# Placement of the rounded layer-0 hidden tiles `h_hi` and `h_lo` within the SBUF overlay map of the fused two-layer kernel

A Trainium2 kernel in raw Bass, reviewed for correctness before it was run.

## The reference

~~~python
import numpy as np
import jax
import jax.numpy as jnp
def _softmax(x, axis=-1):
    return jax.nn.softmax(x, axis=axis)
def _gelu(x):
    return jax.nn.gelu(x, approximate=True)
def _silu(x):
    return jax.nn.silu(x)
def _sigmoid(x):
    return jax.nn.sigmoid(x)
def _layernorm(x, axis=-1, eps=1e-05):
    m = jnp.mean(x, axis=axis, keepdims=True)
    v = jnp.var(x, axis=axis, keepdims=True)
    return (x - m) / jnp.sqrt(v + eps)
def _scatter_add(tgt, idx, src, axis=0):
    return tgt.at[idx].add(src)
def _segment_sum(src, seg, n):
    return jax.ops.segment_sum(src, seg, n)
kernel_name = 'mk_prb_d2_jaxref_r8_1374e3'
def setup_inputs(seed: int=0):
    np.random.seed(seed)
    _w = jnp.asarray
    def _L0_attn_setup():
        import jax, jax.numpy as jnp
        import numpy as np
        DIM = 128
        HEADS = 16
        HEAD_DIM = DIM // HEADS
        ROPE_BASE = 500000.0
        SCALE = HEAD_DIM ** (-0.5)
        def _rope_cos_sin(T, dtype=jnp.float32):
            inv_freq = 1.0 / ROPE_BASE ** (jnp.arange(0, HEAD_DIM, 2, dtype=jnp.float32) / HEAD_DIM)
            t = jnp.arange(T, dtype=jnp.float32)
            freqs = t[:, None] * inv_freq[None, :]
            emb = jnp.concatenate([freqs, freqs], axis=-1)
            return (jnp.cos(emb).astype(dtype), jnp.sin(emb).astype(dtype))
        def _rotate_half(x):
            x1, x2 = jnp.split(x, 2, axis=-1)
            return jnp.concatenate([-x2, x1], axis=-1)
        def _apply_rope(x, cos, sin):
            return x * cos + _rotate_half(x) * sin
        key = jax.random.key(seed)
        k1, k2, k3 = jax.random.split(key, 3)
        B, T = (4, 512)
        x = jax.random.normal(k1, (B, T, DIM), dtype=jnp.float32)
        W_qkv = jax.random.normal(k2, (DIM, 3 * DIM), dtype=jnp.float32) * DIM ** (-0.5)
        W_out = jax.random.normal(k3, (DIM, DIM), dtype=jnp.float32) * DIM ** (-0.5)
        return {'x': x, 'W_qkv': W_qkv, 'W_out': W_out}
    _L0_attn_in = _L0_attn_setup()
    def _L0_ffn_setup():
        import jax, jax.numpy as jnp
        import numpy as np
        H = 128
        I = 64
        E = 64
        G = 8
        TOPK_GROUP = 4
        K = 8
        I_SH = 128
        SCALE = 2.5
        def _route(x, router_w, e_bias):
            T = x.shape[0]
            scores = jax.nn.sigmoid(x.astype(jnp.float32) @ router_w.T.astype(jnp.float32))
            sfc = jax.lax.stop_gradient(scores) + e_bias[None, :]
            group_scores = jax.lax.top_k(sfc.reshape(T, G, E // G), 2)[0].sum(-1)
            _, gidx = jax.lax.top_k(group_scores, TOPK_GROUP)
            gmask = jax.nn.one_hot(gidx, G, dtype=sfc.dtype).sum(1)
            smask = jnp.repeat(gmask, E // G, axis=1)
            masked = jnp.where(smask > 0, sfc, 0.0)
            _, topk_idx = jax.lax.top_k(masked, K)
            w = jnp.take_along_axis(scores, topk_idx, axis=1)
            w = w / (w.sum(-1, keepdims=True) + 1e-20)
            return (topk_idx, w * SCALE)
        key = jax.random.key(seed)
        ks = jax.random.split(key, 9)
        s = 0.02
        return {'hidden_states': jax.random.normal(ks[0], (2, 128, H), jnp.float32), 'router_w': jax.random.normal(ks[1], (E, H), jnp.float32) * s, 'e_bias': jnp.zeros((E,), jnp.float32), 'Wg': jax.random.normal(ks[2], (E, H, I), jnp.float32) * s, 'Wu': jax.random.normal(ks[3], (E, H, I), jnp.float32) * s, 'Wd': jax.random.normal(ks[4], (E, I, H), jnp.float32) * s, 'SWg': jax.random.normal(ks[5], (H, I_SH), jnp.float32) * s, 'SWu': jax.random.normal(ks[6], (H, I_SH), jnp.float32) * s, 'SWd': jax.random.normal(ks[7], (I_SH, H), jnp.float32) * s}
    _L0_ffn_in = _L0_ffn_setup()
    def _L1_attn_setup():
        import jax, jax.numpy as jnp
        import numpy as np
        WINDOW = 4
        TOPK = 8
        key = jax.random.key(seed)
        ks = jax.random.split(key, 14)
        B, N, D = (4, 256, 128)
        s = 0.02
        w = lambda k_, shp: jax.random.normal(k_, shp, jnp.float32) * s
        return {'mu': jax.random.normal(ks[0], (B, N, D), jnp.float32), 'Wq': w(ks[1], (D, D)), 'bq': jnp.zeros((D,), jnp.float32), 'Wk': w(ks[2], (D, D)), 'bk': jnp.zeros((D,), jnp.float32), 'Wv': w(ks[3], (D, D)), 'bv': jnp.zeros((D,), jnp.float32), 'Wm1': w(ks[4], (2 * D, D)), 'bm1': jnp.zeros((D,), jnp.float32), 'Wm2': w(ks[5], (D, D)), 'bm2': jnp.zeros((D,), jnp.float32), 'Wo': w(ks[6], (2 * D, D)), 'bo': jnp.zeros((D,), jnp.float32)}
    _L1_attn_in = _L1_attn_setup()
    def _L1_ffn_setup():
        import jax, jax.numpy as jnp
        import numpy as np
        DIM = 128
        N_EXPERTS = 8
        D_FF = 256
        TOP_K = 2
        key = jax.random.key(seed)
        ks = jax.random.split(key, 5)
        s = 0.02
        return {'x': jax.random.normal(ks[0], (2, 256, DIM), dtype=jnp.float32), 'gate_w': jax.random.normal(ks[1], (N_EXPERTS, DIM), dtype=jnp.float32) * s, 'w1': jax.random.normal(ks[2], (N_EXPERTS, D_FF, DIM), dtype=jnp.float32) * s, 'w2': jax.random.normal(ks[3], (N_EXPERTS, DIM, D_FF), dtype=jnp.float32) * s, 'w3': jax.random.normal(ks[4], (N_EXPERTS, D_FF, DIM), dtype=jnp.float32) * s}
    _L1_ffn_in = _L1_ffn_setup()
    _d = {'L0_attn_x': _L0_attn_in['x'], 'L0_attn_W_qkv': _L0_attn_in['W_qkv'], 'L0_attn_W_out': _L0_attn_in['W_out'], 'L0_ffn_router_w': _L0_ffn_in['router_w'], 'L0_ffn_e_bias': _L0_ffn_in['e_bias'], 'L0_ffn_Wg': _L0_ffn_in['Wg'], 'L0_ffn_Wu': _L0_ffn_in['Wu'], 'L0_ffn_Wd': _L0_ffn_in['Wd'], 'L0_ffn_SWg': _L0_ffn_in['SWg'], 'L0_ffn_SWu': _L0_ffn_in['SWu'], 'L0_ffn_SWd': _L0_ffn_in['SWd'], 'L1_attn_Wq': _L1_attn_in['Wq'], 'L1_attn_bq': _L1_attn_in['bq'], 'L1_attn_Wk': _L1_attn_in['Wk'], 'L1_attn_bk': _L1_attn_in['bk'], 'L1_attn_Wv': _L1_attn_in['Wv'], 'L1_attn_bv': _L1_attn_in['bv'], 'L1_attn_Wm1': _L1_attn_in['Wm1'], 'L1_attn_bm1': _L1_attn_in['bm1'], 'L1_attn_Wm2': _L1_attn_in['Wm2'], 'L1_attn_bm2': _L1_attn_in['bm2'], 'L1_attn_Wo': _L1_attn_in['Wo'], 'L1_attn_bo': _L1_attn_in['bo'], 'L1_ffn_gate_w': _L1_ffn_in['gate_w'], 'L1_ffn_w1': _L1_ffn_in['w1'], 'L1_ffn_w2': _L1_ffn_in['w2'], 'L1_ffn_w3': _L1_ffn_in['w3']}
    _x0 = _d['L0_attn_x']
    _d['L0_attn_x'] = jax.random.normal(jax.random.fold_in(jax.random.key(seed), 1), (32, 256, 128), dtype=_x0.dtype)
    del _x0
    return _d
def reference(L0_attn_x, L0_attn_W_qkv, L0_attn_W_out, L0_ffn_router_w, L0_ffn_e_bias, L0_ffn_Wg, L0_ffn_Wu, L0_ffn_Wd, L0_ffn_SWg, L0_ffn_SWu, L0_ffn_SWd, L1_attn_Wq, L1_attn_bq, L1_attn_Wk, L1_attn_bk, L1_attn_Wv, L1_attn_bv, L1_attn_Wm1, L1_attn_bm1, L1_attn_Wm2, L1_attn_bm2, L1_attn_Wo, L1_attn_bo, L1_ffn_gate_w, L1_ffn_w1, L1_ffn_w2, L1_ffn_w3):
    def _L0_attn_ref(x, W_qkv, W_out):
        import jax, jax.numpy as jnp
        import numpy as np
        DIM = 128
        HEADS = 16
        HEAD_DIM = DIM // HEADS
        ROPE_BASE = 500000.0
        SCALE = HEAD_DIM ** (-0.5)
        def _rope_cos_sin(T, dtype=jnp.float32):
            inv_freq = 1.0 / ROPE_BASE ** (jnp.arange(0, HEAD_DIM, 2, dtype=jnp.float32) / HEAD_DIM)
            t = jnp.arange(T, dtype=jnp.float32)
            freqs = t[:, None] * inv_freq[None, :]
            emb = jnp.concatenate([freqs, freqs], axis=-1)
            return (jnp.cos(emb).astype(dtype), jnp.sin(emb).astype(dtype))
        def _rotate_half(x):
            x1, x2 = jnp.split(x, 2, axis=-1)
            return jnp.concatenate([-x2, x1], axis=-1)
        def _apply_rope(x, cos, sin):
            return x * cos + _rotate_half(x) * sin
        B, T, D = x.shape
        H, hd = (HEADS, HEAD_DIM)
        qkv = (x @ W_qkv).reshape(B, T, 3, H, hd).transpose(2, 0, 3, 1, 4)
        q, k, v = (qkv[0], qkv[1], qkv[2])
        cos, sin = _rope_cos_sin(T, q.dtype)
        q = _apply_rope(q, cos, sin)
        k = _apply_rope(k, cos, sin)
        q_feat = jax.nn.elu(q * SCALE) + 1.0
        k_feat = jax.nn.elu(k) + 1.0
        kv = jnp.einsum('bhtd,bhtv->bhdv', k_feat, v)
        k_sum = k_feat.sum(axis=2)
        denom = jnp.maximum(jnp.einsum('bhtd,bhd->bht', q_feat, k_sum), 1e-06)
        out = jnp.einsum('bhtd,bhdv->bhtv', q_feat, kv) / denom[..., None]
        out = out.transpose(0, 2, 1, 3).reshape(B, T, D)
        return out @ W_out
    def _L0_ffn_ref(hidden_states, router_w, e_bias, Wg, Wu, Wd, SWg, SWu, SWd):
        import jax, jax.numpy as jnp
        import numpy as np
        H = 128
        I = 64
        E = 64
        G = 8
        TOPK_GROUP = 4
        K = 8
        I_SH = 128
        SCALE = 2.5
        def _route(x, router_w, e_bias):
            T = x.shape[0]
            scores = jax.nn.sigmoid(x.astype(jnp.float32) @ router_w.T.astype(jnp.float32))
            sfc = jax.lax.stop_gradient(scores) + e_bias[None, :]
            group_scores = jax.lax.top_k(sfc.reshape(T, G, E // G), 2)[0].sum(-1)
            _, gidx = jax.lax.top_k(group_scores, TOPK_GROUP)
            gmask = jax.nn.one_hot(gidx, G, dtype=sfc.dtype).sum(1)
            smask = jnp.repeat(gmask, E // G, axis=1)
            masked = jnp.where(smask > 0, sfc, 0.0)
            _, topk_idx = jax.lax.top_k(masked, K)
            w = jnp.take_along_axis(scores, topk_idx, axis=1)
            w = w / (w.sum(-1, keepdims=True) + 1e-20)
            return (topk_idx, w * SCALE)
        orig_shape = hidden_states.shape
        x = hidden_states.reshape(-1, orig_shape[-1])
        T = x.shape[0]
        topk_idx, topk_w = _route(x, router_w, e_bias)
        coef = jnp.zeros((T, E), topk_w.dtype).at[jnp.arange(T)[:, None], topk_idx].add(topk_w)
        g = jnp.einsum('th,ehi->tei', x, Wg)
        u = jnp.einsum('th,ehi->tei', x, Wu)
        h = jax.nn.silu(g) * u * coef[:, :, None]
        moe_out = jnp.einsum('tei,eih->th', h, Wd)
        shared = jax.nn.silu(x @ SWg) * (x @ SWu) @ SWd
        return (moe_out + shared).reshape(orig_shape)
    def _L1_attn_ref(mu, Wq, bq, Wk, bk, Wv, bv, Wm1, bm1, Wm2, bm2, Wo, bo):
        import jax, jax.numpy as jnp
        import numpy as np
        WINDOW = 4
        TOPK = 8
        B, N, D = mu.shape
        padded = jnp.pad(mu, ((0, 0), (WINDOW, 0), (0, 0)))
        neighbors = jnp.stack([padded[:, WINDOW - w:WINDOW - w + N, :] for w in range(1, WINDOW + 1)], axis=2)
        self_exp = jnp.broadcast_to(mu[:, :, None, :], neighbors.shape)
        h = jnp.concatenate([self_exp, neighbors], axis=-1)
        h = jax.nn.silu(h @ Wm1 + bm1) @ Wm2 + bm2
        local_msgs = h.mean(axis=2)
        q = mu @ Wq + bq
        k = mu @ Wk + bk
        v = mu @ Wv + bv
        scores = jnp.einsum('bnd,bmd->bnm', q, k) / np.sqrt(D).astype(np.float32)
        causal_mask = jnp.triu(jnp.ones((N, N), dtype=bool), k=1)
        scores = jnp.where(causal_mask[None], -jnp.inf, scores)
        if N > TOPK:
            topk_v, topk_i = jax.lax.top_k(scores, TOPK)
            bi = jnp.arange(B)[:, None, None]
            ni = jnp.arange(N)[None, :, None]
            sparse = jnp.full_like(scores, -jnp.inf).at[bi, ni, topk_i].set(topk_v)
            attn = jax.nn.softmax(sparse, axis=-1)
        else:
            attn = jax.nn.softmax(scores, axis=-1)
        glob = jnp.einsum('bnm,bmd->bnd', attn, v)
        return jnp.concatenate([local_msgs, glob], axis=-1) @ Wo + bo
    def _L1_ffn_ref(x, gate_w, w1, w2, w3):
        import jax, jax.numpy as jnp
        import numpy as np
        DIM = 128
        N_EXPERTS = 8
        D_FF = 256
        TOP_K = 2
        orig_shape = x.shape
        xf = x.reshape(-1, orig_shape[-1])
        scores = jnp.einsum('td,ed->te', xf, gate_w)
        probs = jax.nn.softmax(scores.astype(jnp.float32), axis=-1)
        weights, idx = jax.lax.top_k(probs, TOP_K)
        weights = weights / jnp.sum(weights, axis=-1, keepdims=True)
        weights = weights.astype(x.dtype)
        x1 = jax.nn.silu(jnp.einsum('td,efd->tef', xf, w1))
        x3 = jnp.einsum('td,efd->tef', xf, w3)
        out_all = jnp.einsum('tef,edf->ted', x1 * x3, w2)
        expert_outs = jnp.take_along_axis(out_all, idx[:, :, None], axis=1)
        result = jnp.einsum('tkd,tk->td', expert_outs, weights)
        return result.reshape(orig_shape)
    x = L0_attn_x
    xn = _layernorm(x, axis=-1)
    x = x + _L0_attn_ref(xn, L0_attn_W_qkv, L0_attn_W_out) + _L0_ffn_ref(xn, L0_ffn_router_w, L0_ffn_e_bias, L0_ffn_Wg, L0_ffn_Wu, L0_ffn_Wd, L0_ffn_SWg, L0_ffn_SWu, L0_ffn_SWd)
    xn = _layernorm(x, axis=-1)
    x = x + _L1_attn_ref(xn, L1_attn_Wq, L1_attn_bq, L1_attn_Wk, L1_attn_bk, L1_attn_Wv, L1_attn_bv, L1_attn_Wm1, L1_attn_bm1, L1_attn_Wm2, L1_attn_bm2, L1_attn_Wo, L1_attn_bo) + _L1_ffn_ref(xn, L1_ffn_gate_w, L1_ffn_w1, L1_ffn_w2, L1_ffn_w3)
    return x
_drawn_inputs = setup_inputs
def setup_inputs(seed=0):
    import zlib
    import numpy as np
    out = dict(_drawn_inputs(seed))
    spreads = {'L0_ffn_e_bias': (0.0, 0.8),
     'L1_attn_bq': (0.0, 2.0),
     'L1_attn_bk': (0.0, 2.0),
     'L1_attn_bv': (0.0, 2.0),
     'L1_attn_bm1': (0.0, 2.0),
     'L1_attn_bm2': (0.0, 1.984),
     'L1_attn_bo': (0.0, 0.55)}
    factors = {'L0_ffn_router_w': 8.0,
     'L0_ffn_Wg': 8.0,
     'L0_ffn_Wu': 8.0,
     'L0_ffn_Wd': 8.0,
     'L0_ffn_SWg': 8.0,
     'L0_ffn_SWu': 8.0,
     'L0_ffn_SWd': 8.0,
     'L1_attn_Wq': 23.64,
     'L1_attn_Wk': 19.575,
     'L1_attn_Wv': 16.81,
     'L1_attn_Wm1': 8.0,
     'L1_attn_Wm2': 7.825,
     'L1_ffn_gate_w': 8.0,
     'L1_ffn_w1': 8.0,
     'L1_ffn_w2': 8.0,
     'L1_ffn_w3': 8.0}
    for name, (base, spread) in spreads.items():
        noise = np.random.default_rng([zlib.crc32(name.encode()), seed]).standard_normal(out[name].shape)
        drawn = base * np.exp(spread * noise) if base else spread * noise
        out[name] = jnp.asarray(drawn.astype(out[name].dtype))
    for name, factor in factors.items():
        out[name] = (out[name] * factor).astype(out[name].dtype)
    return out
~~~

## The kernel before

This version passed the check below.

Parts that the change does not touch are left out, as marked.

~~~python
from contextlib import ExitStack
import concourse.bass as bass
import numpy as np
from concourse import mybir
FP32 = mybir.dt.float32
FP32R = mybir.dt.float32r
INT32 = mybir.dt.int32
ALU = mybir.AluOpType
ACT = mybir.ActivationFunctionType
AX = mybir.AxisListType.X
P = 128
SEQ = 256
TOKENS = 32 * SEQ
CHUNK = 512
ROWS = CHUNK // P
SEQS = CHUNK // SEQ
CHUNKS = TOKENS // CHUNK
HEADS, HEAD = 16, 8
ROPE_BASE = 500000.0
EXPERTS0, FF0, GROUPS0, TOP_GROUPS0, TOP0, SCALE0 = 64, 64, 8, 4, 8, 2.5
EXPERTS1, FF1, TOP1 = 8, 256, 2
WINDOW, TOP_KEYS = 4, 8
PAIRS0 = EXPERTS0 * FF0 // P
TILES0 = PAIRS0 + 1
HALVES1 = FF1 // P
PARTS1 = EXPERTS1 * HALVES1
FAR = -1.0e30
CHOSEN = -5.0e29
EPS_LN, EPS_DEN, EPS_W = 1e-5, 1e-6, 1e-20
KEYS = [(0, P), (P, SEQ)]
KEYCOLS = P + SEQ
STAGES_W = 10
DOWN_PART = 8
RING = 4
LAG0, LAG1 = 4, 3
TILES_UNDER_XS, TILES_UNDER_XST, TILES_UNDER_WEIGHTS = 8, 12, 22
HBUFS = 5
HI_BUFS, LO_BUFS, SPLIT_LATE = 1, 1, 3
COEF_TILES = 4
COEF_RING = 3
COEF_LOADS = PAIRS0 // COEF_TILES
TILES = CHUNKS * TILES0
SPARSE = CHUNKS - 1
SPARE1 = EXPERTS1 - 1
BLOCKS1 = TOP1 * SPARSE + SPARE1
REGION = SPARSE * CHUNK
SLOTS = EXPERTS1 * REGION + SPARE1 * CHUNK
SPARSE_UNITS = BLOCKS1 * HALVES1
UNITS1 = SPARSE_UNITS + PARTS1
STEPS = TILES + UNITS1 + 8
ROW1 = P + 2
COMBINE = UNITS1 - 3
COMBINED = STEPS - TILES - COMBINE
KEY0 = 1 << 17
BUFS1 = 5
XPLACES = 8
XBUFS = 3
YRING = 7
ATTENTION0 = [(1, "keys0"), (2, "k_rope"), (4, "q"), (5, "q_copy"), (6, "k_min"), (8, "q_cos"), (9, "q_sin"), (10, "q_min"),
              (12, "feat_exp"), (13, "q_feat"), (14, "k_feat"), (16, "kvsum"), (17, "kvmask"), (19, "num0"), (20, "num1"), (20, "mix0"),
              (24, "mix1"), (26, "mixT")]
FINISH0 = [(4, "yT"), (5, "y_add")]
ROUTE0 = [(0, "stats0"), (2, "norm0"), (4, "xT0"), (5, "x_lo0"), (8, "vr0"), (8, "vr1"), (9, "score"),
          (18, "choice"), (18, "pair4"), (19, "pair2"), (20, "pair1"), (21, "gtop"), (22, "gstrike"), (23, "groups"), (24, "top8"),
          (25, "strike"), (26, "weigh"), (28, "coefT")]
ROUTE0_SECOND = [(at + 2 if at < 10 else at + 1 if at < 14 else at, what) for at, what in ROUTE0]
ROUTE1 = [(5, "stats1"), (7, "norm1"), (8, "xT1"), (9, "x_lo1"), (10, "vl0"), (10, "vl1"), (11, "top1"), (12, "gate_exp"), (23, "softmax"), (30, "select"),
          (31, "prefix"), (39, "rank"), (40, "key"), (41, "first2"), (42, "slot"), (43, "send0"), (45, "send1"), (47, "send2"), (48, "send3"),
          (49, "send4"), (51, "send5"), (53, "send6"), (54, "send7")]
ROUTE1_THEN = [(at, what) for at, what in ROUTE1 if not what.startswith("send")] + [(43 + n, f"send{n}") for n in range(TOP1 * ROWS)]
ROUTE1_LAST = [(5, "stats1"), (7, "norm1"), (8, "xT1"), (9, "x_lo1"), (10, "vl0"), (10, "vl1"), (11, "top1"), (12, "gate_exp"), (14, "softmax"), (15, "select"),
               (16, "prefix"), (17, "rank"), (18, "key"), (19, "first2"), (20, "slot"), (20, "table"), (21, "send0"), (21, "send1"), (22, "send2"), (22, "send3"),
               (23, "send4"), (23, "send5"), (24, "send6"), (24, "send7")]
ROUTE1_DENSE = [(5, "stats1"), (7, "norm1"), (8, "xT1"), (9, "x_lo1"), (10, "vl0"), (10, "vl1"), (11, "top1"), (12, "gate_exp"), (23, "softmax"), (28, "select"),
                (30, "gates"), (33, "gatesT")]
ATTENTION1 = [(10, "q1"), (11, "v1"), (12, "s0"), (13, "s0_mask"), (13, "s1"), (14, "s1_mask"), (15, "top"), (16, "strike0"), (17, "strike1"),
              (18, "attend_exp"), (21, "sum0"), (22, "sum1"), (23, "p0"), (23, "near"), (24, "p1"), (24, "self"), (25, "add1"), (26, "hear1"), (26, "mixa"),
              (26, "add2"), (27, "hear2"), (27, "mixa_add"), (27, "add3"), (28, "hear3"), (28, "add4"), (29, "hear4"), (32, "mixl"), (32, "mixl_add")]
LATE1 = [(3, "near"), (3, "self"), (4, "mixa"), (4, "add1"), (5, "hear1"), (5, "mixa_add"), (5, "add2"), (6, "hear2"), (6, "add3"), (7, "hear3"),
         (7, "add4"), (8, "hear4"), (10, "mixl"), (11, "mixl_add")]
ATTENTION1_UNITS = [(at if what == "v1" else at + 2, what) for at, what in ATTENTION1 if what not in [late for _, late in LATE1]]
ATTENTION1_UNITS += [(SPARSE_UNITS + at, what) for at, what in LATE1]
PREP1 = [(28, "w1"), (29, "fold"), (30, "fold_lo"), (31, "zero")]
FIRST_ROWS = [(-5, "xsT", 0), (-4, "xs_lo", 0), (-3, "xsT", 1), (-2, "xs_lo", 1)]
PROLOGUE = ["stats0", "norm0", "split", "split", "xT0", "split", "x_lo0", "split", "vr0", "vr1", "split", "score", "split", "gate0", "gate1", "q", "q_copy",
            "choice", "pair4", "pair2", "pair1", "gtop", "gstrike", "groups", "top8", "strike", "weigh", "keys0",
            "coefT", "up0", "up1", "split", "split", "k_rope", "split", "k_min", "split"]
TILES_FIRST = 2
SPLITS_BEFORE = PROLOGUE.count("split")
SPLITS_FROM = 4
SPLITS1_FIRST, SPLITS1_EACH = 2, 2
SPLITS1 = [(14, "part0"), (16, "part1")]
EARLY0 = [(1, "q_cos"), (1, "q_sin"), (2, "q_min"), (5, "feat_exp"), (7, "q_feat"), (8, "k_feat"), (10, "kvsum"), (11, "kvmask"), (12, "num0"), (13, "num1"), (13, "mix0"),
          (14, "mix1"), (16, "mixT")]
TAKES = {"xT0": "x_lo0", "vr0": "score", "vr1": "score", "coefT": "coefT", "keys0": "keys0",
         "q": "q_copy", "kvsum": "kvmask", "num0": "mix0", "num1": "mix1", "mixT": "mixT", "yT": "y_add", "fold": "fold_lo",
         "xT1": "x_lo1", "vl0": "v1", "vl1": "v1", "rank": "key", "q1": "q1", "s0": "s0_mask", "s1": "s1_mask", "p0": "p0",
         "p1": "p1", "near": "near", "self": "add4", "mixa": "mixa_add", "mixl": "mixl_add", "xsT": "xs_lo", "ysT": "ys",
         "gatesT": "gatesT"}
def splits1(c):
    return SPLITS1_FIRST <= c < SPLITS1_FIRST + PARTS1 // SPLITS1_EACH
def make_plan():
    plan = [[] for _ in range(STEPS)]
    prologue = []
    n = 0
    for what in PROLOGUE:
        if what == "split":
            prologue.append((what, n))
            n += 1
        else:
            prologue.append((what, 0))
    for g in range(TILES):
        c, j = divmod(g, TILES0)
        steps = [(FINISH0, c - 1)] if c > 0 else []
        steps += [(ATTENTION0 if c > 0 else EARLY0, c)]
        steps += [(ROUTE0 if c > 0 else ROUTE0_SECOND, c + 1)] if c + 1 < CHUNKS else []
        steps += [(ROUTE1 if c < SPARSE else ROUTE1_LAST, c - 1), (ATTENTION1, c - 1)] if c > 0 else [(PREP1, 0)]
        steps += [(SPLITS1, c)] if splits1(c) else []
        plan[g] += [(what, c - 2) for at, what in (ROUTE1 if c < SPARSE else ROUTE1_THEN) if at == j + TILES0 and c > 1]
        plan[g] += [(what, key) for table, key in steps for at, what in table if at == j]
        if c == 0 and SPLITS_FROM <= g < TILES0 + SPLITS_FROM - SPLITS_BEFORE:
            plan[g].append(("split", g - SPLITS_FROM + SPLITS_BEFORE))
    for at, what, key in FIRST_ROWS:
        plan[TILES + at].append((what, key))
    for u, steps in enumerate(plan[TILES:]):
        t, f = divmod(u, HALVES1)
        if f == 0 and 3 <= t < BLOCKS1 + 3:
            steps += [("ys", t - 3)] + [(f"put{r}", t - 3) for r in range(ROWS)]
        if t + 2 < BLOCKS1:
            steps.append(("xs_lo" if f else "xsT", t + 2))
        if f == 1 and 2 <= t < BLOCKS1 + 2:
            steps.append(("ysT", t - 2))
        steps += [(what, CHUNKS - 1) for table in (FINISH0, ROUTE1_DENSE, ATTENTION1_UNITS) for at, what in table if at == u]
        steps += [("combine", c) for c in range(COMBINED) if u == COMBINE + c]
        steps += [(what, BLOCKS1) for at, what in ((3, "ysT"), (4, "last")) if u == UNITS1 - 1 + at]
    used, count, held, free = {}, [0, 0, 0], {}, [0, 1, 2]
    for g, steps in enumerate([prologue] + plan):
        for what, key in steps:
            if what in TAKES:
                assert free, (g - 1 - TILES, what, key, held)
                b = free.pop(0)
                used[what, key] = (b, count[b])
                count[b] += 1
                held.setdefault((TAKES[what], key), []).append(b)
            free += held.pop((what, key), [])
    return prologue, plan, used
def build_program(nc, x, ffn_w, att0_w, att0_f, att0_c, e_bias, att1_w, att1_f, att1_b, att1_c, common_c, out):
    ctx = ExitStack()
    with ctx:
        def sb(name, shape, dtype=FP32, within=ctx):
            return within.enter_context(nc.sbuf_tensor(name, [P] + list(shape), dtype))
        def sem(name):
            return ctx.enter_context(nc.semaphore(name))
        def dram(name, shape, dtype=FP32):
            return nc.dram_tensor(name, tuple(shape), dtype, kind="Internal").ap()
        slots_x = dram("slots_x", [SLOTS, ROW1])
        y_kept = dram("y_kept", [TOP1 * TOKENS + BLOCKS1 * CHUNK, P])
        x1_kept = dram("x1_kept", [CHUNKS, CHUNK, P])
        coef_kept = dram("coef_kept", [CHUNKS, EXPERTS0, CHUNK])
        gates_kept = dram("gates_kept", [EXPERTS1, CHUNK])
        w_kept = dram("w_kept", [PARTS1, P, 2 * 2 * P])
        xres = sb("xres", [RING, ROWS, P])
        xnT = sb("xnT", [2, 2, CHUNK], FP32R)
        xnT1 = sb("xnT1", [2, CHUNK], FP32R)
        coef = sb("coef", [ROWS, EXPERTS0])
        coefT = sb("coefT", [CHUNK // 2])
        coef_b = sb("coef_b", [COEF_RING, COEF_TILES, CHUNK])
        silu_h = sb("silu_h", [HBUFS, CHUNK])
        h_hi = sb("h_hi", [HI_BUFS, CHUNK], FP32R)
        h_lo = sb("h_lo", [LO_BUFS, CHUNK], FP32R)
        yT = sb("yT", [CHUNK])
        rows0 = sb("rows0", [CHUNK])
        rows1 = sb("rows1", [2, ROWS, ROW1])
        empty = sb("empty", [ROWS, ROW1])
        mix_a = sb("mix_a", [CHUNK])
        k_low = mix_a
        common = sb("common", [3 * P + 8 + 16 + 64 + BLOCKS1 + ROWS])
        ident, neg_before, neg_ones = common[:, 0:P], common[:, P:2 * P], common[:, 2 * P:3 * P]
        region0, steps16, upto8, numbers, row_of = (common[:, 3 * P + a:3 * P + b] for a, b in (
            (0, 8), (8, 24), (24, 88), (88, 88 + BLOCKS1), (88 + BLOCKS1, 88 + BLOCKS1 + ROWS)))
        w_out = sb("w_out", [P])
        stats = sb("stats", [2, ROWS, 6])
        mean_var = sb("mean_var", [2, ROWS, 2])
        rstd = sb("rstd", [2, ROWS])
        shift = sb("shift", [2, ROWS])
        minus_half = sb("minus_half", [ROWS])
        c0 = sb("att0_const", [P + 4 * SEQ + HEADS])
        same_head = c0[:, 0:P]
        cosq, sinq, cosk, sink = (c0[:, P + n * SEQ:P + (n + 1) * SEQ] for n in range(4))
        head_of = c0[:, P + 4 * SEQ:]
        w0 = sb("w0", [2, P], FP32R)
        w_kvr = sb("w_kvr", [2 * P + EXPERTS0])
        x_plain = sb("x_plain", [CHUNK])
        bias0 = sb("bias0", [EXPERTS0])
        kf = sb("kf", [CHUNK])
        qf = sb("qf", [CHUNK])
        q_turned = sb("q_turned", [CHUNK])
        tmp0 = sb("tmp0", [CHUNK])
        mix_rows = tmp0
        v0 = sb("v0", [2, ROWS, P + 1])
        kv = sb("kv", [SEQS, P + HEADS])
        den_inv = sb("den_inv", [ROWS * HEADS])
        score0 = sb("score0", [ROWS * EXPERTS0])
        sfc = sb("sfc", [ROWS * EXPERTS0])
        struck = sb("struck", [ROWS * EXPERTS0])
        hi4, lo4 = (struck[:, n * P:(n + 1) * P].rearrange("p (g e) -> p g e", e=4) for n in range(2))
        hi2, mi2, lo2 = (coef[:, n].rearrange("p (g e) -> p g e", e=2) for n in range(3))
        g_a = sb("g_a", [ROWS, GROUPS0])
        g_top = sb("g_top", [ROWS, 8])
        g_four = sb("g_four", [ROWS, 8])
        g_m = sb("g_m", [ROWS, GROUPS0])
        best0 = sb("best0", [ROWS, 8])
        wsum0 = sb("wsum0", [ROWS])
        causal = sb("causal", [KEYCOLS])
        w1 = sb("w1", [2, 3 * P], FP32R)
        w_vl = sb("w_vl", [P + EXPERTS1 + 2])
        w_local = sb("w_local", [P])
        b1 = sb("b1", [6])
        b_q, b_k, b_v, b_m1, b_m2, b_o = (b1[:, n:n + 1] for n in range(6))
        b_qk, b_qb = b_q, b_k
        q_key_bias = sb("q_key_bias", [ROWS])
        best1 = sb("best1", [ROWS, 8])
        top_neg = sb("top_neg", [ROWS])
        psum1 = sb("psum1", [ROWS])
        gate = sb("gate", [ROWS, EXPERTS1])
        gtop = sb("gtop", [ROWS, 8])
        gtwo = sb("gtwo", [ROWS, 8])
        gleft = sb("gleft", [ROWS, EXPERTS1])
        gsel = sb("gsel", [ROWS + 1, EXPERTS1])
        gsum = sb("gsum", [ROWS])
        gbefore = sb("gbefore", [ROWS + 1, EXPERTS1])
        left = sb("left", [EXPERTS1])
        gkey = sb("gkey", [ROWS, EXPERTS1])
        gkeys = sb("gkeys", [ROWS, 8])
        gmatch = sb("gmatch", [ROWS, TOP1, EXPERTS1])
        gw = sb("gw", [ROWS, TOP1])
        slot_of = sb("slot_of", [ROWS, TOP1], INT32)
        counted = sb("counted", [EXPERTS1, 16])
        tiles_e = sb("tiles_e", [EXPERTS1])
        upto = sb("upto", [EXPERTS1, EXPERTS1])
        ends = sb("ends", [EXPERTS1])
        past = sb("past", [BLOCKS1, EXPERTS1])
        expert_of = sb("expert_of", [BLOCKS1])
        begins = sb("begins", [BLOCKS1])
        y_to = sb("y_to", [XPLACES, ROWS], INT32)
        y_past = sb("y_past", [ROWS])
        y_row = sb("y_row", [XPLACES, ROWS])
        block_row = sb("block_row", [BLOCKS1], INT32)
        block_w = sb("block_w", [BLOCKS1], INT32)
        early = ExitStack()
        w_raw = sb("w_raw", [STAGES_W, 3, P], within=early)
        raw1 = sb("raw1", [4 * P + EXPERTS1], within=early)
        f1 = sb("f1", [4 * P], within=early)
        w_m2T, w_ol, w_og, w_kT = (f1[:, n * P:(n + 1) * P] for n in range(4))
        early.close()
        qT = sb("qT", [CHUNK])
        kT = sb("kT", [CHUNK])
        v1 = sb("v1", [CHUNK])
        scores = sb("scores", [SEQS, KEYCOLS])
        rest = sb("rest", [SEQS, KEYCOLS])
        near = sb("near", [SEQS, WINDOW + SEQ])
        at_msg = ExitStack()
        part_raw = sb("part_raw", [SPLITS1_EACH, 2, P], within=at_msg)
        part_split = sb("part_split", [SPLITS1_EACH, 2, 2, P], FP32R, within=at_msg)
        at_msg.close()
        msg = sb("msg", [3, CHUNK])
        ffn0 = ExitStack()
        w_two = sb("w_two", [PAIRS0 // 2, 5 * 2, P], FP32R, within=ffn0)
        w_last = sb("w_last", [2 * 2, P], FP32R, within=ffn0)
        w_dn = sb("w_dn", [PAIRS0 // 2 + 1, P], within=ffn0)
        ffn0.close()
        at_rows = ExitStack()
        xs = sb("xs", [XPLACES, ROWS, ROW1], within=at_rows)
        xsT = sb("xsT", [XBUFS, 2, CHUNK], FP32R, within=at_rows)
        at_rows.close()
        y_back = sb("y_back", [XPLACES * ROWS * ROW1 + XBUFS * 2 * CHUNK])[:, 0:YRING * TOP1 * CHUNK].rearrange("p (b k n) -> p b k n", b=YRING, k=TOP1)
        w_block = sb("w_block", [BUFS1, HALVES1, 2, 2, P], FP32R)
        w_down = sb("w_down", [BUFS1, HALVES1, P])
        ys = sb("ys", [BUFS1, ROWS, P])
        x1_back = sb("x1_back", [SPARSE - 6, CHUNK])
        raw0 = silu_h[:, :, :].rearrange("p a b -> p (a b)")[:, 0:P]
        def bank(name):
            return ctx.enter_context(nc.psum_tensor(name, [P, CHUNK], FP32))
        ps_gate = [bank("ps_gate0"), bank("ps_gate1")]
        ps_up = [bank("ps_up0"), bank("ps_up1")]
        ps_y = bank("ps_y")
        ps_side = [bank("ps_side0"), bank("ps_side1"), bank("ps_side2")]
        x_in = [sem(f"x_in{n}") for n in range(RING)]
        w_in = [sem(f"w_in{n}") for n in range(STAGES_W)]
        common_in, raw0_in, kvr_in, c0_in, w_out_in, bias0_in = (sem(n) for n in ("common_in", "raw0_in", "kvr_in", "c0_in", "w_out_in", "bias0_in"))
        w_dn_in = [sem(f"w_dn_in{n}") for n in range(PAIRS0 // 2 // DOWN_PART + 1)]
        raw1_in, causal_in, f1_in, b1_in = (sem(n) for n in ("raw1_in", "causal_in", "f1_in", "b1_in"))
        part_in, w_kept_out = sem("part_in"), sem("w_kept_out")
        zero_out, x1_out, gates_out, gates_in, x1_in, stored = (sem(n) for n in ("zero_out", "x1_out", "gates_out", "gates_in", "x1_in", "stored"))
        sent = [sem("sent0"), sem("sent1")]
        wb_in, wd_in = ([sem(f"{n}{b}") for b in range(BUFS1)] for n in ("wb_in", "wd_in"))
        xs_in, landed = ([sem(f"{n}{b}") for b in range(XPLACES)] for n in ("xs_in", "landed"))
        y_in = [sem(f"y_in{n}") for n in range(YRING)]
        pe_gate, pe_up, pe_down, pe_mix = (sem(n) for n in ("pe_gate", "pe_up", "pe_down", "pe_mix"))
        act_silu, act_y = (sem(n) for n in ("act_silu", "act_y"))
        dve_h1, dve_h = (sem(n) for n in ("dve_h1", "dve_h"))
        coef_out, coef_in = sem("coef_out"), [sem(f"coef_in{n}") for n in range(COEF_RING)]
        coef_first = [sem(f"coef_first{n}") for n in range(COEF_TILES)]
        act_whi, pool_wlo, act_part, pool_part = sem("act_whi"), sem("pool_wlo"), sem("act_part"), sem("pool_part")
        act_hhi, pool_hlo, pool_h = sem("act_hhi"), sem("pool_hlo"), sem("pool_h")
        side_done = [sem(f"side_done{n}") for n in range(3)]
        side_read = [sem(f"side_read{n}") for n in range(3)]
        dve_const, act_w0, dve_w0, pool_clear, pool_zero, act_w1, dve_w1, act_fold, dve_table = (
            sem(n) for n in ("dve_const", "act_w0", "dve_w0", "pool_clear", "pool_zero", "act_w1", "dve_w1", "act_fold", "dve_table"))
        act_plain, act_xhi0, act_xhi1 = (sem(n) for n in ("act_plain", "act_xhi0", "act_xhi1"))
        dve_var, pool_rstd, act_norm = ([sem(f"{n}{layer}") for layer in range(2)] for n in ("dve_var", "pool_rstd", "act_norm"))
        coef_rows = sem("coef_rows")
        pool_krope, pool_kmin, pool_qrope, pool_qmin = (
            sem(n) for n in ("pool_krope", "pool_kmin", "pool_qrope", "pool_qmin"))
        q_in, dve_qhalves = sem("q_in"), sem("dve_qhalves")
        act_kexp, act_qexp, act_qrelu, dve_kfeat, pool_qfeat = (
            sem(n) for n in ("act_kexp", "act_qexp", "act_qrelu", "dve_kfeat", "pool_qfeat"))
        dve_gate, act_gate, dve_sel, dve_slot, dve_gw, dve_gates, pool_mark, pool_before, dve_logit1, dve_strike1, act_attend, dve_sum, act_keys = (
            sem(n) for n in ("dve_gate", "act_gate", "dve_sel", "dve_slot", "dve_gw", "dve_gates", "pool_mark", "pool_before", "dve_logit1",
                                 "dve_strike1", "act_attend", "dve_sum", "act_keys"))
        dve_add, act_msg, pool_heard = (sem(n) for n in ("dve_add", "act_msg", "pool_heard"))
        act_xshi, dve_y_row, pool_y_to, dve_out, dve_last = (sem(n) for n in ("act_xshi", "dve_y_row", "pool_y_to", "dve_out", "dve_last"))
        dve_own = sem("dve_own")
        prologue, plan, used = make_plan()
        def done(what, key):
            b, n = used[what, key]
            return side_done[b], n + 1
        def read(what, key):
            b, n = used[what, key]
            return side_read[b], n + 1
        def wait_bank(eng, what, key):
            b, n = used[what, key]
            if n > 0:
                eng.wait_ge(side_read[b], n)
            return ps_side[b]
        def side_bank(what, key):
            return ps_side[used[what, key][0]]
        def f32(ap):
            return ap.bitcast(FP32)
        def seqs(ap):
            return ap.rearrange("p (s t) -> p s t", s=SEQS)
        def sent_all(eng, c):
            eng.wait_ge(sent[c % 2], 16 * TOP1 * ROWS * (c // 2 + 1))
        def x1_at(c):
            if c < SPARSE - 6:
                return x1_back[:, c]
            if c < SPARSE - 2:
                return coef_b[:, 2, c - SPARSE + 6]
            return (kf, qf)[c - SPARSE + 2][:, :]
        def pair(s):
            return range(2 * s, 2 * s + 2)
        def by_row(ap):
            return ap.rearrange("p (r e) -> p r e", r=ROWS)
        def flat(ap):
            return ap.rearrange("p r d -> p (r d)")
        def tile_of(g):
            return divmod(g, TILES0)
        def scaled_before(g):
            if g >= TILES:
                return CHUNKS * PAIRS0 + max(g - TILES - SPARSE_UNITS, 0)
            c, j = tile_of(g)
            return c * PAIRS0 + j
        def odd(g):
            return 0 <= g < TILES and g % TILES0 % 2 == 1
        def odd_before(g):
            c, j = tile_of(g)
            return c * (PAIRS0 // 2) + j // 2
        def odd_at(n):
            c, k = divmod(n, PAIRS0 // 2)
            return c * TILES0 + 2 * k + 1
        def by_pool(g):
            return TILES0 <= g < TILES and scaled(g) and not odd(g)
        def pool_coefs_before(g):
            c, j = tile_of(g)
            return max(c - 1, 0) * (PAIRS0 // 2) + (j + 1) // 2 if c > 0 else 0
        def dve_before(g):
            return scaled_before(g) - pool_coefs_before(g) if g < TILES else scaled_before(g) - (CHUNKS - 1) * (PAIRS0 // 2)
        def wait_coef(eng, g, wait):
            q, k = divmod(scaled_before(g), COEF_TILES)
            if q == 0:
                eng.wait_ge(coef_first[k], 2 * 16)
            elif wait:
                eng.wait_ge(coef_in[q % COEF_RING], 2 * 16 * (q // COEF_RING + (q % COEF_RING > 0)))
            return q, k
        def weights0(j):
            if j == TILES0 - 1:
                parts = w_last[:, :, :]
            else:
                parts = w_two[:, j // 2, 4:10] if j % 2 else w_two[:, j // 2, 0:4]
            return parts.rearrange("p (a b) d -> p a b d", b=2)
        def raw_of(n):
            return w_raw[:, n % STAGES_W, 0:2 + n % 2]
        def dense(g):
            return TILES + SPARSE_UNITS <= g < TILES + UNITS1
        def scaled(g):
            return dense(g) or g < TILES and g % TILES0 < PAIRS0
        ffn1_w = ffn_w[TILES0:]
        x_rows = x.rearrange("(c r p) d -> c p r d", r=ROWS, p=P)
        last_rows = out.rearrange("(c r p) d -> c p r d", r=ROWS, p=P)[CHUNKS - 1]
        out_rows = out.rearrange("(c p r) d -> c p (r d)", r=ROWS, p=P)
        y_rows = y_kept[0:TOP1 * TOKENS].rearrange("(k c p r) d -> c p k (r d)", k=TOP1, c=CHUNKS, p=P)
        place = [(s, at, width) for s in range(SEQS) for at, width in KEYS]
        MIX1 = [(2 * s + n, 2 * s + v, (s, k)) for s in range(SEQS) for n, v, k in ((0, 0, 0), (1, 0, 1), (1, 1, 2))]
        def sync(eng):
            def load_weights(n):
                eng.dma_start(raw_of(n), ffn_w[n, :, 0:(2 + n % 2) * P].rearrange("p (k d) -> p k d", k=2 + n % 2)).then_inc(w_in[n % STAGES_W], 16)
            def load_x(c):
                eng.dma_start(xres[:, c % RING], x_rows[c]).then_inc(x_in[c % RING], 16)
            def clear(c):
                if c == 0:
                    eng.wait_ge(pool_clear, 2)
                    eng.dma_start(slots_x[EXPERTS1 * REGION:].rearrange("(p m r) d -> p m (r d)", p=P, m=SPARE1),
                                  flat(empty).unsqueeze(1).to_broadcast([P, SPARE1, ROWS * ROW1])).then_inc(zero_out, 16)
                rows = slots_x[0:EXPERTS1 * REGION].rearrange("(e c p r) d -> c p e (r d)", e=EXPERTS1, c=SPARSE, p=P)[c]
                eng.wait_ge(zero_out, 16 * (c + 1))
                eng.dma_start(rows, flat(empty).unsqueeze(1).to_broadcast([P, EXPERTS1, ROWS * ROW1])).then_inc(zero_out, 16)
            load_x(0)
            eng.dma_start(raw0, att0_w[:, 0:P]).then_inc(raw0_in, 16)
            eng.dma_start(w_kvr[:, :], att0_w[:, P:]).then_inc(kvr_in, 16)
            eng.dma_start(common[:, :], common_c).then_inc(common_in, 16)
            for n in range(STAGES_W // 2):
                load_weights(n)
            eng.dma_start(bias0[:, :], e_bias.partition_broadcast(P)).then_inc(bias0_in, 16)
            for n in range(STAGES_W // 2, STAGES_W):
                load_weights(n)
            eng.dma_start(c0[:, :], att0_c).then_inc(c0_in, 16)
            load_x(1)
            even = ffn_w[0:PAIRS0, :, 2 * P:].rearrange("(n t) p d -> t p n d", t=2)[0]
            for n in range(PAIRS0 // 2 // DOWN_PART):
                these = slice(n * DOWN_PART, (n + 1) * DOWN_PART)
                eng.dma_start(w_dn[:, these], even[:, these]).then_inc(w_dn_in[n], 16)
            eng.dma_start(w_dn[:, PAIRS0 // 2], ffn_w[PAIRS0, :, 2 * P:]).then_inc(w_dn_in[-1], 16)
            def load_rest(n):
                if n == 15:
                    eng.dma_start(w_out[:, :], att0_f).then_inc(w_out_in, 16)
                elif n == TILES0 - 9:
                    eng.dma_start(raw1[:, :], att1_w).then_inc(raw1_in, 16)
                    eng.dma_start(f1[:, :], att1_f).then_inc(f1_in, 16)
                    eng.dma_start(b1[:, :], att1_b).then_inc(b1_in, 16)
                elif n == TILES0 - 6:
                    load_x(2)
                elif n == TILES0 - 3:
                    eng.dma_start(causal[:, :], att1_c).then_inc(causal_in, 16)
                    load_x(3)
            def keep_coef(c):
                eng.wait_ge(*read("coefT", c))
                blocks = coef_kept[c].rearrange("e (i h t) -> h e i t", h=2, t=P)
                for h in range(2):
                    eng.dma_start(blocks[h], coefT[h * EXPERTS0:(h + 1) * EXPERTS0, :].rearrange("p (i t) -> p i t", t=P)).then_inc(coef_out, 16)
                eng.wait_ge(coef_out, 2 * 16 * (c + 1))
            def load_coef_tile(k):
                rows = coef_kept[0].rearrange("(t h) n -> h t n", h=2)
                for h in range(2):
                    eng.dma_start(coef_b[h * FF0:(h + 1) * FF0, 0, k], rows[h, k].partition_broadcast(FF0)).then_inc(coef_first[k], 16)
            def turn_q(c):
                eng.wait_ge(*read("q", c))
                if c > 0:
                    eng.wait_ge(pool_qrope, c)
                for t in range(2):
                    eng.dma_start(q_turned[t * P // 2:(t + 1) * P // 2], qf[(1 - t) * P // 2:(2 - t) * P // 2]).then_inc(q_in, 16)
            split_first = [what for what, _ in prologue if what in ("split", "coefT")].index("coefT")
            loaded = 2
            for n in range(TILES0):
                if n == split_first:
                    turn_q(0)
                    keep_coef(0)
                    for k in range(COEF_TILES):
                        load_coef_tile(k)
                    load_coef(eng, 0, 1)
                tile = max(g for g, steps in enumerate([prologue] + plan) if ("split", n) in steps) - 1
                while loaded < COEF_LOADS and tile >= max(COEF_TILES * (loaded - COEF_RING + 1), 2):
                    load_coef(eng, 0, loaded)
                    loaded += 1
                eng.wait_ge(pool_wlo, n + 1)
                if n + STAGES_W < TILES0:
                    load_weights(n + STAGES_W)
                load_rest(n)
            while loaded < COEF_LOADS:
                load_coef(eng, 0, loaded)
                loaded += 1
# ... lines 481 to 593 left out
        def tensor(eng):
# ... lines 595 to 627 left out
            def last_products(g):
# ... lines 629 to 634 left out
                if odd(g):
                    n, w = odd_before(g), weights0(j)[:, 2]
                    hi, lo = h_hi[:, n % HI_BUFS], h_lo[:, n % LO_BUFS]
                    eng.wait_ge(act_hhi, n + 1)
                    eng.matmul(ps_y[:, :], w[:, 0], hi, start=False, stop=False)
# ... lines 640 to 1218 left out
        def scalar(eng):
# ... lines 1220 to 1227 left out
            def h_round(g):
                n = odd_before(g)
                eng.wait_ge(dve_h, dve_before(g) + 1)
                if n >= HI_BUFS:
                    eng.wait_ge(pe_down, odd_at(n - HI_BUFS) + 1)
                eng.copy(h_hi[:, n % HI_BUFS], silu_h[:, g % HBUFS]).then_inc(act_hhi)
            def y_out(c):
                if c > 0:
# ... lines 1236 to 1401 left out
        def gpsimd(eng):
# ... lines 1403 to 1492 left out
            def h_rest(g):
                n = odd_before(g)
                eng.wait_ge(act_hhi, n + 1)
                if n >= LO_BUFS:
                    eng.wait_ge(pe_down, odd_at(n - LO_BUFS) + 1)
                eng.tensor_tensor(h_lo[:, n % LO_BUFS], silu_h[:, g % HBUFS], f32(h_hi[:, n % HI_BUFS]), ALU.subtract).then_inc(pool_hlo)
            eng.memset(empty[:, :, :], 0.0).then_inc(pool_clear)
            for n, (what, key) in enumerate(prologue):
# ... lines 1501 to 1530 left out
def shape_constants():
# ... lines 1532 to 1543 left out
    angle = np.tile(np.concatenate([freqs, freqs], 1), (1, HEADS))
# ... lines 1545 to 1556 left out
def kernel(**inputs):
# ... lines 1558 to 1586 left out
    args = [nc.dram_tensor(f"in_{k}", v.shape, mybir.dt.from_np(v.dtype), kind="ExternalInput").ap() for k, v in arrays.items()]
    out = nc.dram_tensor("out", (TOKENS, P), FP32, kind="ExternalOutput").ap()
# ... lines 1589 to 1592 left out
~~~

## The change

The change lowers the SBUF peak by 4 KiB per partition. `h_hi` and `h_lo`, the float32r halves of the hidden activations of odd layer-0 tiles, leave the permanent front of SBUF. They are declared at the back, beside `x1_back`, in the area that is reused once the layer-0 weights' stack `ffn0` is closed. Instructions, semaphores and the plan stay as they were.

~~~diff
--- before.py
+++ after.py
@@ -165,10 +165,8 @@
         coef = sb("coef", [ROWS, EXPERTS0])
         coefT = sb("coefT", [CHUNK // 2])
         coef_b = sb("coef_b", [COEF_RING, COEF_TILES, CHUNK])
         silu_h = sb("silu_h", [HBUFS, CHUNK])
-        h_hi = sb("h_hi", [HI_BUFS, CHUNK], FP32R)
-        h_lo = sb("h_lo", [LO_BUFS, CHUNK], FP32R)
         yT = sb("yT", [CHUNK])
         rows0 = sb("rows0", [CHUNK])
         rows1 = sb("rows1", [2, ROWS, ROW1])
         empty = sb("empty", [ROWS, ROW1])
@@ -276,8 +274,12 @@
         y_back = sb("y_back", [XPLACES * ROWS * ROW1 + XBUFS * 2 * CHUNK])[:, 0:YRING * TOP1 * CHUNK].rearrange("p (b k n) -> p b k n", b=YRING, k=TOP1)
         w_block = sb("w_block", [BUFS1, HALVES1, 2, 2, P], FP32R)
         w_down = sb("w_down", [BUFS1, HALVES1, P])
         ys = sb("ys", [BUFS1, ROWS, P])
+        at_back = ExitStack()
+        h_hi = sb("h_hi", [HI_BUFS, CHUNK], FP32R, )
+        h_lo = sb("h_lo", [LO_BUFS, CHUNK], FP32R, )
+        at_back.close()
         x1_back = sb("x1_back", [SPARSE - 6, CHUNK])
         raw0 = silu_h[:, :, :].rearrange("p a b -> p (a b)")[:, 0:P]
         def bank(name):
             return ctx.enter_context(nc.psum_tensor(name, [P, CHUNK], FP32))
~~~

## The check

The check is the build for the chip, then a run in the instruction-level simulator with its race detector on. The run must end, and the outputs must be finite and agree with the reference within bounds. The ways it can end:

A. it passes
B. a data race: two accesses to the same memory (SBUF, PSUM or DRAM) that nothing orders, a PSUM bank conflict among them
C. a semaphore race: a wait that different increments can meet, or an increment or clear that is not ordered with a wait and can change what the wait sees
D. deadlock or hang: instructions wait on each other for ever, whether the build finds the cycle, the simulator stops, or the run times out
E. NaN or inf turns up in an output or on the way
F. wrong values: finite, but they differ from the reference by more than the check allows
G. a read of memory that was never written or still holds another tile's data, or an access out of bounds
H. the build refuses the kernel: no space, an operand or instruction that the hardware rules do not allow, or a check of the builder such as low-precision accumulation
I. the chip stops the program with an error

## The review, before the run

The diff changes no instruction, wait or increment. Only addresses move, so the review is of lifetimes and overlays.

**How the map works.** `sb` enters each tensor into a stack, and closing that stack frees its bytes for the next allocations. The existing code depends on this. The permanent tensors, the early or message area and the 23168 floats of `ffn0` already come to roughly 57,000 floats per partition. That is close to the 224 KiB which the Trainium skill's page "SBUF — State Buffer" gives for a partition, so the tensors after `ffn0.close()` must lie on top of the layer-0 weights.

**Offsets from the start of `ffn0`, in floats per partition.**
- `w_two` is 16·10·128 = 20480, or 1280 per pair of tiles. `w_last` fills 20480–20992 and `w_dn` 20992–23168.
- After the close, `y_back` (over `xs` and `xsT`) takes 0–7232, `w_block` goes to 12352, `w_down` to 13632 and `ys` to 16192.
- The constants agree with this map. 4160/1280 gives 8 tiles under `xs`, 7232/1280 gives 12, and 13632/1280 gives 22, as in `TILES_UNDER_XS, TILES_UNDER_XST, TILES_UNDER_WEIGHTS = 8, 12, 22`.
- The new `h_hi` is 16192–16704 and `h_lo` is 16704–17216. `x1_back` becomes 17216–21824.

**Lifetimes.** Everything else placed after `ffn0.close()` belongs to layer 1 or to the handover at the end of layer 0. `h_hi` and `h_lo` do not: `odd(g)` is true for odd tiles of every chunk from g = 1 to the end of layer 0. `w_two` is resident for all 16 chunks. Both are live together and now share bytes:
- `h_hi` covers half of part 6 and all of parts 7–9 of `w_two[:, 12]` (up and down weights of tile 25), plus the first 64 floats of tile 26.
- `h_lo` covers the rest of tile 26's parts and the first 64 floats of tile 27.

`at_back` does not help. The two `sb` calls pass no `within`, so it closes empty. Passing it would leave these addresses the same.

**Ordering.** `h_round` waits for `dve_h` and for `pe_down` of the previous odd tile. `h_rest` waits for `act_hhi` and `pe_down`. These protect reuse of the h buffers, not `w_two`. From `SPLITS_FROM` and `SPLITS_BEFORE = 9`, split n runs at step n − 5, so tiles 25, 26 and 27 are split at steps 20, 21 and 22. By the names `act_whi` and `pool_wlo`, ScalarE writes the high parts and GpSimd the low parts.

Around step 20, `h_hi` of tile 15 or 17 is still waiting for its down product, given `LAG0` = 4. GpSimd's `h_rest` and TensorE's `eng.matmul(ps_y[:, :], w[:, 0], hi, ...)` read it. The split's ScalarE and GpSimd writes to the same bytes have no visible reason to wait for those reads. Around step 20, ScalarE learns of `pe_down` for odd tile n only at the next `h_round`.

From then on ScalarE's `eng.copy(h_hi...)` for tile 21 also writes under TensorE's reads of the up weights of tile 25, with nothing ordering the pair. In every later chunk tiles 25–27 would multiply by activations, so the values would be wrong even if no race were reported. The race comes early in chunk 0, long before any output comparison.

**Checked and safe.**
- Space: the back now ends at 21824, below 23168, so the peak falls by 1024 floats.
- Early area: its relative overlays are unchanged. The message area ends at 5128, past the early tensors' 4872, so `ffn0` still clears them.
- `x1_back` now reaches all of `w_last` and 832 floats of `w_dn`. It is used for layer 1's combine; its load waits are not shown, and this is secondary.
- Dtypes, shapes and semaphore counts are unchanged, so no new hang appears.
- No never-written bytes are read: both owners write first. An ownership check might instead object to a read of the other tensor's bytes.

**Least trust:** the two `sb` lines for `h_hi` and `h_lo` after `ys`.

Chances: A 3%, B 84%, C 1%, D 1%, E 1%, F 5%, G 4%, H 1%, I 0%.

Forecast: B

## The result

The version read memory that it had not written, or went out of bounds.

~~~text
RuntimeError: Attempt to read data for sbuf tensor h_hi (id: 101) accessed memory that's potentially conflicting with
  - w_two (line 151, 
~~~

## The repair

A later version passed the same check. Against the failing version:

~~~diff
--- before.py
+++ after.py
@@ -260,31 +260,29 @@
         at_msg = ExitStack()
         part_raw = sb("part_raw", [SPLITS1_EACH, 2, P], within=at_msg)
         part_split = sb("part_split", [SPLITS1_EACH, 2, 2, P], FP32R, within=at_msg)
         at_msg.close()
         msg = sb("msg", [3, CHUNK])
         ffn0 = ExitStack()
         w_two = sb("w_two", [PAIRS0 // 2, 5 * 2, P], FP32R, within=ffn0)
         w_last = sb("w_last", [2 * 2, P], FP32R, within=ffn0)
         w_dn = sb("w_dn", [PAIRS0 // 2 + 1, P], within=ffn0)
+        h_hi = sb("h_hi", [HI_BUFS, CHUNK], FP32R, within=ffn0)
+        h_lo = sb("h_lo", [LO_BUFS, CHUNK], FP32R, within=ffn0)
         ffn0.close()
         at_rows = ExitStack()
         xs = sb("xs", [XPLACES, ROWS, ROW1], within=at_rows)
         xsT = sb("xsT", [XBUFS, 2, CHUNK], FP32R, within=at_rows)
         at_rows.close()
         y_back = sb("y_back", [XPLACES * ROWS * ROW1 + XBUFS * 2 * CHUNK])[:, 0:YRING * TOP1 * CHUNK].rearrange("p (b k n) -> p b k n", b=YRING, k=TOP1)
         w_block = sb("w_block", [BUFS1, HALVES1, 2, 2, P], FP32R)
         w_down = sb("w_down", [BUFS1, HALVES1, P])
         ys = sb("ys", [BUFS1, ROWS, P])
-        at_back = ExitStack()
-        h_hi = sb("h_hi", [HI_BUFS, CHUNK], FP32R, )
-        h_lo = sb("h_lo", [LO_BUFS, CHUNK], FP32R, )
-        at_back.close()
         x1_back = sb("x1_back", [SPARSE - 6, CHUNK])
         raw0 = silu_h[:, :, :].rearrange("p a b -> p (a b)")[:, 0:P]
         def bank(name):
             return ctx.enter_context(nc.psum_tensor(name, [P, CHUNK], FP32))
         ps_gate = [bank("ps_gate0"), bank("ps_gate1")]
         ps_up = [bank("ps_up0"), bank("ps_up1")]
         ps_y = bank("ps_y")
         ps_side = [bank("ps_side0"), bank("ps_side1"), bank("ps_side2")]
         x_in = [sem(f"x_in{n}") for n in range(RING)]
~~~

## Which parts matter

Each of these was run through the same check:

- only the part of the repair at lines 269 to 269 (from `ffn0.close()`) of the failing version: was refused by the build ("ValueError: Tensor name 'h_hi' already used (TensorDebugInfo(tensor_name='h_hi', format='NHC', shape=VecI64([128, 1, 512]))) /   line 1593, in kernel: build_program(nc, *args, out) /   line 281, in build_program: h_hi = sb("h_hi", [HI_BUFS, CHUNK], FP32R, )")

## Why

The fault is the place of the two declarations `h_hi = sb("h_hi", [HI_BUFS, CHUNK], FP32R, )` and `h_lo = sb("h_lo", [LO_BUFS, CHUNK], FP32R, )`. They stand after `ffn0.close()`, so they receive bytes that `w_two` also holds. `w_two` stays in use through layer 0, and so do they.

Offsets below are in floats per partition from the start of `ffn0`.
- `w_two` covers 0 to 20480, with 1280 floats per pair of tiles.
- After the close, `y_back` ends at 7232, `w_block` at 12352, `w_down` at 13632 and `ys` at 16192.
- `h_hi` is therefore 16192–16704 and `h_lo` is 16704–17216, both inside `w_two`.
- Pair 12 starts at 15360, so `h_hi` covers half of its part 6, parts 7 to 9, and the first 64 floats of tile 26.

The message names a read of `h_hi` and the owner `w_two`. A complete `h_round` copy would give all the bytes to `h_hi`. So some `w_two` write must have come between that copy and a read of the result. Only the splits of tiles 25 and 26 touch those bytes.

`PROLOGUE` holds ten splits, so by the plan split n runs at step n − 6 from step 4 on, and those two fall at steps 19 and 20. By then layer 0 is already handing odd tiles through `h_hi`. Two reads of it are printed: `f32(h_hi[:, n % HI_BUFS])` in `h_rest` on GpSimd, and the matmul with `hi` on TensorE. The check stopped at such a read because some of the bytes had last been written as `w_two`.

In the repair, the two added lines with `within=ffn0`, before `ffn0.close()`, are the cure. They place `h_hi` and `h_lo` right after `w_dn`, at 23168–24192, while the weights still hold their own bytes. `x1_back` then runs from 16192 to 20800, so none of the back tensors printed here reaches them. The overlap is gone, so this is more than silencing the checker.

Deleting the two old declarations has to go with it. The added lines alone were refused by the build, because the name `h_hi` was already used. Deleting `at_back = ExitStack()` and `at_back.close()` is tidying: nothing was entered into that stack. Passing `within=at_back` would have left `h_hi` and `h_lo` at the same addresses and let `x1_back` share them (not run).

The repaired layout peaks at 24192 floats from the start of `ffn0`. Before the change it was 23168 there plus 1024 in front, the same total. The 1024 floats saved by the failing version were bytes of live weights.

The evidence does not settle which read raised the error, nor for which odd tile. It also does not settle whether the race detector would have reported the unordered accesses had the run gone on. The split bodies, which by the names `act_whi` and `pool_wlo` write `w_two`, are left out.

## On a chip

Yes, by the code and the address arithmetic (not run on a chip). The high part of tile 25's down weights, at 16384–16512, lies inside `h_hi`; the printed plan splits layer-0 weights only in the prologue and in chunk 0, so every later chunk would multiply by activations there and give wrong sums, and in chunk 0 a split can overwrite an activation before it is read.

## The review in hindsight

The review named the cause: the two `sb` lines after `ys`, the range 16192–17216 inside `w_two`, the tiles 25 to 27, and a split landing between the `h_hi` copy and its reads. Its step numbers are one too high: `SPLITS_BEFORE` is 10, not 9, so tiles 25, 26 and 27 are split at steps 19, 20 and 21. The argument does not depend on that. It chose another letter, B, and gave G 4%.

The step that fell short is "No never-written bytes are read: both owners write first." That closes only one part of G. Another part, a read of bytes that hold another tensor's data, follows from the review's own timeline: `h_hi` written, tile 25 split over it, `h_hi` read. Its next sentence, "An ownership check might instead object to a read of the other tensor's bytes", states the actual result and then gives it little weight.

"The race comes early in chunk 0, long before any output comparison" compares the race only with a value mismatch. It assumes without checking that the race report also precedes an ownership refusal. Two differently named tensors on the same bytes, alternately written, were the sign that the read itself could be refused.

## What to carry to other kernels

When a tensor is moved into an area that a closed stack has freed, compute its offsets and list every tensor of that stack that covers them. Then compare when each is still used: a close during construction says nothing about when the machine is finished with the bytes. If two names share bytes while both are live, count a refused read of the other's data as a first failure alongside a race report. A saving in the peak that comes from such an overlap is no saving; here the repaired layout went back to the earlier peak.
